# A change to a kernel

A Trainium2 kernel in raw Bass. Each change is traced through the code before it is run; then its result is given, and at the end why.

## The inputs

From the reference program:

~~~python
kernel_name = 'mk_conv_preact_d1_conv_nchw256_r4_664ca6'
_drawn_inputs = setup_inputs
def setup_inputs(seed: int=0):
    np.random.seed(seed)
    _w = jnp.asarray
    def _rec_inputs():
        import jax
        import jax.numpy as jnp
        _gk = jax.random.key(seed)
        x = -0.0003929 + 0.9999 * jax.random.normal(jax.random.fold_in(_gk, 1), (16, 64, 16, 16), jnp.float32)
        return x
    x = _rec_inputs()
    def _L0_conv_setup():
        import jax, jax.numpy as jnp
        import numpy as np
        HEADS = 8
        DIM_HEAD = 16
        DIM = 64
        HIDDEN = HEADS * DIM_HEAD
        EPS = 1e-05
        def group_norm(x, w, b, groups, eps=EPS):
            B, C, H, W = x.shape
            xg = x.reshape(B, groups, C // groups, H, W)
            mu = xg.mean(axis=(2, 3, 4), keepdims=True)
            var = xg.var(axis=(2, 3, 4), keepdims=True)
            xg = (xg - mu) * jax.lax.rsqrt(var + eps)
            x = xg.reshape(B, C, H, W)
            return x * w[None, :, None, None] + b[None, :, None, None]
        key = jax.random.key(seed)
        ks = jax.random.split(key, 4)
        B, H, W = (16, 16, 16)
        x = jax.random.normal(ks[0], (B, DIM, H, W), dtype=jnp.float32)
        qkv_w = jax.random.normal(ks[1], (3 * HIDDEN, DIM), dtype=jnp.float32) * 0.02
        qkv_b = jnp.zeros((3 * HIDDEN,), dtype=jnp.float32)
        out_w = jax.random.normal(ks[2], (DIM, HIDDEN), dtype=jnp.float32) * 0.02
        out_b = jnp.zeros((DIM,), dtype=jnp.float32)
        gn1_w = jnp.ones((DIM,), dtype=jnp.float32)
        gn1_b = jnp.zeros((DIM,), dtype=jnp.float32)
        gn2_w = jnp.ones((DIM,), dtype=jnp.float32)
        gn2_b = jnp.zeros((DIM,), dtype=jnp.float32)
        return {'x': x, 'gn1_w': gn1_w, 'gn1_b': gn1_b, 'qkv_w': qkv_w, 'qkv_b': qkv_b, 'out_w': out_w, 'out_b': out_b, 'gn2_w': gn2_w, 'gn2_b': gn2_b}
    _L0_conv_all = _L0_conv_setup()
    _L0_conv_in = {k: v for k, v in _L0_conv_all.items() if k in ('gn1_w', 'gn1_b', 'qkv_w', 'qkv_b', 'out_w', 'out_b', 'gn2_w', 'gn2_b')}
    del _L0_conv_all
    return {'x': x, 'L0_conv_gn1_w': _L0_conv_in['gn1_w'], 'L0_conv_gn1_b': _L0_conv_in['gn1_b'], 'L0_conv_qkv_w': _L0_conv_in['qkv_w'], 'L0_conv_qkv_b': _L0_conv_in['qkv_b'], 'L0_conv_out_w': _L0_conv_in['out_w'], 'L0_conv_out_b': _L0_conv_in['out_b'], 'L0_conv_gn2_w': _L0_conv_in['gn2_w'], 'L0_conv_gn2_b': _L0_conv_in['gn2_b']}
def setup_inputs(seed=0):
    import zlib
    import numpy as np
    out = dict(_drawn_inputs(seed))
    spreads = {'L0_conv_gn1_w': (1.0, 0.6),
     'L0_conv_gn1_b': (0.0, 0.507),
     'L0_conv_qkv_b': (0.0, 0.1),
     'L0_conv_out_b': (0.0, 0.1),
     'L0_conv_gn2_w': (1.0, 0.2),
     'L0_conv_gn2_b': (0.0, 0.1)}
    factors = {'L0_conv_qkv_w': 3.233}
    for name, (base, spread) in spreads.items():
        noise = np.random.default_rng([zlib.crc32(name.encode()), seed]).standard_normal(out[name].shape)
        drawn = base * np.exp(spread * noise) if base else spread * noise
        out[name] = jnp.asarray(drawn.astype(out[name].dtype))
    for name, factor in factors.items():
        out[name] = (out[name] * factor).astype(out[name].dtype)
    return out
~~~

## The kernel

This version passes the check below. Parts that the changes do not touch are left out, as marked.

~~~python
import numpy as np
import concourse.bass as bass
import concourse.mybir as mybir
from contextlib import ExitStack
F32 = mybir.dt.float32
F32R = mybir.dt.float32r
ALU = mybir.AluOpType
ACT = mybir.ActivationFunctionType
AX = mybir.AxisListType
IMAGES, CHANNELS, SIDE = 16, 64, 16
PIX = SIDE * SIDE
HEADS, DIM = 8, 16
HIDDEN = HEADS * DIM
PAIRS = IMAGES // 2
P = 2 * CHANNELS
CHUNKS = PIX // 128
BLOCKS = 2 * CHUNKS
GROUPS = 32
GROUP_CH = CHANNELS // GROUPS
EPS = 1e-5
QSCALE = DIM ** -0.5
GROUPED = ((0, 1), (1, 2), (2, 4), (4, 8))
DMA = 16
GN1_W, GN1_B, OUT_B, GN2_W, GN2_B, LOW_ROW, PARAMS = range(7)
TILE = 64
TILES = HIDDEN // TILE
CENTER, AVG_IMAGE, MATRICES = slice(0, P), slice(P, 2 * P), 2 * P + TILE
HEAD_MASK = slice(2 * P, 2 * P + TILE)
Q, KV = slice(0, HIDDEN), slice(HIDDEN, 3 * HIDDEN)
FOLDS = CHANNELS + 1
IMAGE_SIZE = CHANNELS * PIX
EARLY = 2
WARM = (7, 3, 2, 3)
def attention_kernel(nc, x, params, weights, b_qkv, matrices, out):
    ctx = ExitStack()
    with ctx:
        def sb(name, shape, dt=F32):
            return ctx.enter_context(nc.sbuf_tensor(name, shape, dt))
        def sem(name):
            return ctx.enter_context(nc.semaphore(name))
        def bank(name, shape):
            return ctx.enter_context(nc.psum_tensor(name, shape, F32))
        x_sb = sb("x_sb", [P, PAIRS, PIX])
        par_avg = sb("par_avg", [P, PARAMS + P])
        par, avg_group = par_avg[:, 0:PARAMS], par_avg[:, PARAMS:PARAMS + P]
        mats = sb("mats", [P, MATRICES])
        w_all = sb("w_all", [P, 3 * HIDDEN + FOLDS])
        w_f, wo_sb = w_all[:, 0:3 * HIDDEN], w_all[:, 3 * HIDDEN:]
        brow = sb("brow", [P, 3 * HIDDEN])
        bhigh = sb("bhigh", [P, 3 * HIDDEN], F32R)
        bsplit = sb("bsplit", [P, 3 * HIDDEN], F32R)
        ones = sb("ones", [P, 512], F32R)
        scales = sb("scales", [P, 512], F32R)
        xstat = sb("xstat", [P, PAIRS, 6])
        xmv = sb("xmv", [P, PAIRS, 2])
        dev = sb("dev", [P, PAIRS])
        dev2 = sb("dev2", [P, PAIRS])
        gvar = sb("gvar", [P, PAIRS])
        minus_mean_x = sb("minus_mean_x", [P, PAIRS])
        scaled_mean = sb("scaled_mean", [P, PAIRS])
        pow_in = sb("pow_in", [P, 2, PAIRS])
        rstd = sb("rstd", [P, 2, PAIRS])
        minus_half = sb("minus_half", [P, PAIRS])
        coef_a = sb("coef_a", [P, PAIRS])
        mean_a = sb("mean_a", [P, PAIRS])
        coef_b = sb("coef_b", [P, PAIRS])
# ... lines 67 to 84 left out
        obc = sb("obc", [P, 1])
# ... lines 86 to 93 left out
        res = sb("res", [P, PAIRS, PIX])
        kv_ps = [bank(f"kv_ps{u}", [128, 2, CHUNKS, 2, HEADS, DIM]) for u in range(2)]
        q_ps = bank("q_ps", [128, 2, 2, PIX])
        o_ps = [bank(f"o_ps{u}", [128, 512]) for u in range(2)]
        MEAN, VAR = PIX + 2 * TILE, PIX + 2 * TILE + 1
        AVG, OBC = 512 - 2 * PAIRS, 512 - 2 * PAIRS - 1
        gavg_banks = (o_ps[0], o_ps[1]) * 2
        x_in = [sem(f"x_in{n}") for n in range(len(GROUPED))]
        par_in, mats_in, w_in, b_in = (sem(n) for n in ("par_in", "mats_in", "w_in", "b_in"))
        half_ready, b_zero, ones_ready, scales_ready = sem("half_ready"), sem("b_zero"), sem("ones_ready"), sem("scales_ready")
        w_ready, bhigh_ready, b_ready = sem("w_ready"), sem("bhigh_ready"), sem("b_ready")
        wsum_step, wsum_ready = sem("wsum_step"), sem("wsum_ready")
        obc_ready = sem("obc_ready")
        xstat_ready, xmv_ready, gavg_done = sem("xstat_ready"), sem("xmv_ready"), sem("gavg_done")
        dev_ready, dev2_ready, gvar_ready = sem("dev_ready"), sem("dev2_ready"), sem("gvar_ready")
        mean_x_ready, scaled_ready = sem("mean_x_ready"), sem("scaled_ready")
        pow_ready, rstd_ready, mean_a_ready = sem("pow_ready"), sem("rstd_ready"), sem("mean_a_ready")
        pow0_ready, rstd0_ready, mean_r_ready = sem("pow0_ready"), sem("rstd0_ready"), sem("mean_r_ready")
        coef_ready, rest_ready = sem("coef_ready"), sem("rest_ready")
# ... lines 113 to 126 left out
        def rows(image):
            return slice(image * CHANNELS, (image + 1) * CHANNELS)
        def folded(image):
            return slice(image * FOLDS, (image + 1) * FOLDS)
        def context_of(r):
            return o_ps[r][:, PIX:PIX + 2 * TILE].rearrange("p (i d) -> p i d", i=2)
        def there(p):
            return 0 <= p < PAIRS
        def wait(eng, semaphore, value):
            if value > 0:
                eng.wait_ge(semaphore, value)
        def group_of(p):
            return next(g for g, (a, b) in enumerate(GROUPED) if p < b)
        def of(tensor, p):
            return tensor[:, p:p + 1]
        block = ctx.enter_context(nc.Block())
        @block.sync
        def _(sp):
            x_pair = x.rearrange("(p b) c n -> p (b c) n", b=2)
            o_pair = out.rearrange("(p b) c n -> p (b c) n", b=2)
            for n, (a, b) in enumerate(GROUPED):
                sp.dma_start(x_sb[:, a:b, :], x_pair[a:b].rearrange("p c n -> c p n")).then_inc(x_in[n], DMA)
            for p in range(PAIRS):
                sp.wait_ge(res_ready, p + 1)
                sp.dma_start(o_pair[p], res[:, p, :]).then_inc(stored, DMA)
            sp.wait_ge(stored, DMA * PAIRS)
        @block.gpsimd
        def _(pool):
            nc.gpsimd.memset(minus_half[:], -0.5).then_inc(half_ready, 1)
            nc.gpsimd.memset(scales[:].bitcast(F32), QSCALE).then_inc(scales_ready, 1)
            def group_rstd(g):
                a, b = GROUPED[g]
                pool.wait_ge(pow_ready, g + 1)
                nc.gpsimd.tensor_tensor(rstd[:, 1, a:b], pow_in[:, 1, a:b], minus_half[:, a:b],
                                        ALU.pow).then_inc(rstd_ready, 1)
            def residual_rstd():
                pool.wait_ge(pow0_ready, 1)
                nc.gpsimd.tensor_tensor(rstd[:, 0, :], pow_in[:, 0, :], minus_half[:],
                                        ALU.pow).then_inc(rstd0_ready, 1)
            def key_sums(p):
                if not 0 <= p < PAIRS - 1:
                    return
                r = p % 2
                pool.wait_ge(kexp_ready, p + 1)
                wait(pool, tree_step, 3 * p)
                e = ek[:, r, :].rearrange("p (g d) -> p g d", d=DIM)
                nc.gpsimd.tensor_tensor(tree[:], e[:, :, 0:8], e[:, :, 8:16], ALU.add).then_inc(tree_step, 1)
                pool.wait_ge(tree_step, 3 * p + 1)
                nc.gpsimd.tensor_tensor(tree2[:], tree[:, :, 0:4], tree[:, :, 4:8],
                                        ALU.add).then_inc(tree_step, 1)
                pool.wait_ge(tree_step, 3 * p + 2)
                wait(pool, ksum_ready, p)
                nc.gpsimd.tensor_tensor(tree3[:], tree2[:, :, 0:2], tree2[:, :, 2:4],
                                        ALU.add).then_inc(tree_step, 1)
                pool.wait_ge(tree_step, 3 * p + 3)
                wait(pool, rks_ready, p - 1)
                nc.gpsimd.tensor_tensor(ks[:, r, :], tree3[:, :, 0], tree3[:, :, 1],
                                        ALU.add).then_inc(ksum_ready, 1)
            def gn2_scale(p):
                if not there(p):
                    return
                r = p % 2
                pool.wait_ge(ve_ready, p + 1)
                wait(pool, coef_o_ready, p - 1)
                nc.gpsimd.tensor_tensor(orstd[:, r:r + 1], ve[:, r:r + 1], minus_half[:, 0:1],
                                        ALU.pow).then_inc(gn2_ready, 1)
            def residual(p):
                if not there(p):
                    return
                pool.wait_ge(rest_ready, 1)
                nc.gpsimd.tensor_scalar(skip[:, p, :], x_sb[:, p, :], of(coef_p, p), of(rest0, p),
                                        ALU.mult, ALU.add).then_inc(skip_ready, 1)
            pool.wait_ge(half_ready, 1)
            group_rstd(0)
            group_rstd(1)
            key_sums(0)
            group_rstd(2)
            key_sums(1)
            group_rstd(3)
            residual_rstd()
            key_sums(2)
            for i in range(3, PAIRS):
                residual(i - 3)
                gn2_scale(i - 3)
                key_sums(i)
            residual(PAIRS - 3)
            gn2_scale(PAIRS - 3)
            residual(PAIRS - 2)
            residual(PAIRS - 1)
            gn2_scale(PAIRS - 2)
            gn2_scale(PAIRS - 1)
        @block.scalar
        def _(act):
            act.dma_start(par_avg[:], params).then_inc(par_in, DMA)
            act.dma_start(w_all[:, 0:3 * HIDDEN + CHANNELS], weights).then_inc(w_in, DMA)
            act.wait_ge(b_zero, 1)
            act.dma_start(brow[0:97:32, :], b_qkv).then_inc(b_in, DMA)
            act.dma_start(mats[:], matrices).then_inc(mats_in, DMA)
            act.preload_act_table(ACT.Exp)
            def bias_high():
                act.wait_ge(b_in, DMA)
                nc.scalar.activation(bhigh[:], brow[:], ACT.Copy).then_inc(bhigh_ready, 1)
            def affine(p):
                if not EARLY <= p < PAIRS:
                    return
                act.wait_ge(coef_ready, group_of(p) + 1)
                for image in range(2):
                    wait(act, kv_done[image], p - 1)
                    wait(act, q_done[image], p - 1)
                nc.scalar.activation(xn[:, p % 2, :], x_sb[:, p, :], ACT.Identity, bias=of(coef_b, p),
                                     scale=of(coef_a, p)).then_inc(xn_ready[p % 2], 1)
            def key_exp(p):
                if not there(p):
                    return
                r = p % 2
                act.wait_ge(ksub_ready, p + 1)
                nc.scalar.activation(ek[:, r, :], ek[:, r, :], ACT.Exp).then_inc(kexp_ready, 1)
            def query_exp(p):
                if not there(p):
                    return
                r = p % 2
                act.wait_ge(qmax_ready, p + 1)
                wait(act, out_done, p - 1)
                wait(act, rq_ready, p - 1)
                for image in range(2):
                    last = nc.scalar.activation(eq[:, r, image, :], q_ps[:, image, 0, :], ACT.Exp,
                                                bias=nqmax[:, r, image:image + 1],
                                                accum_out=qs[:, r, image:image + 1])
                last.then_inc(qexp_ready, 1)
            def fold_copy(p):
                if not there(p):
                    return
                r = p % 2
                act.wait_ge(fold_done, 2 * TILES * (p + 1))
                act.wait_ge(rq_ready, p + 1)
                wait(act, out_done, p - 1)
                for image in range(2):
                    last = nc.scalar.activation(fold[:, r, image, :], o_ps[r][:, folded(image)],
                                                ACT.Copy, scale=rq[:, r, image:image + 1])
                last.then_inc(fold_ready, 1)
            def squares(p):
                if not there(p):
                    return
                r = p % 2
                act.wait_ge(out_done, p + 1)
                act.wait_ge(nb_ready, p + 1)
                wait(act, var_done, p - 1)
                nc.scalar.activation(osq[:], o_ps[r][:, 0:PIX], ACT.Square, bias=of(nb, r),
                                     accum_out=of(ssq, r)).then_inc(ssq_ready, 1)
            def centred(p):
                if not there(p):
                    return
                r = p % 2
                wait(act, res_ready, p - 1)
                nc.scalar.activation(oc[:, r, :], o_ps[r][:, 0:PIX], ACT.Identity,
                                     bias=of(nb, r)).then_inc(oc_ready, 1)
            bias_high()
            key_exp(0)
# ... lines 285 to 296 left out
            squares(PAIRS - 1)
            centred(PAIRS - 1)
        @block.tensor
        def _(pe):
            def warm_up(count, to):
                for n in range(count):
                    nc.tensor.matmul(to, ones[:, 0:128], ones[:], start=True, stop=True,
                                     skip_group_check=True)
            def group_average(g):
                a, b = GROUPED[g]
                pe.wait_ge(xmv_ready, g + 1)
                wait(pe, pow_ready, g - 1)
                ins = nc.tensor.matmul(gavg_banks[g][:, AVG:AVG + 2 * (b - a)], avg_group,
                                       xmv[:, a:b, :], start=True, stop=True, skip_group_check=True)
                if g == 2:
                    pe.wait_ge(mats_in, DMA)
                    ins = nc.tensor.matmul(gavg_banks[g][:, OBC:OBC + 1], mats[:, CENTER],
                                           par[:, OUT_B:OUT_B + 1], start=True, stop=True,
                                           skip_group_check=True)
                ins.then_inc(gavg_done, 1)
            def first_bias():
                pe.wait_ge(b_in, DMA)
                for image in range(2):
                    one = slice(image * CHANNELS, image * CHANNELS + 32)
                    nc.tensor.matmul(kv_ps[0][:, image, :, :, :, :], ones[one, 0:128].bitcast(F32),
                                     brow[one, KV].unsqueeze(1).broadcast_to([32, CHUNKS, 2 * HIDDEN]),
                                     start=True, stop=False, skip_group_check=True)
            def bias(p):
                r = p % 2
                wait(pe, vs_ready, p - 1)
                pe.wait_ge(b_ready, 1)
                for image in range(2):
                    nc.tensor.matmul(kv_ps[r][:, image, :, :, :, :], ones[rows(image), 0:128],
                                     bsplit[rows(image), KV].unsqueeze(1).broadcast_to(
                                         [CHANNELS, CHUNKS, 2 * HIDDEN]),
                                     start=True, stop=False, skip_group_check=True)
            def keys_values(p):
                if not there(p):
                    return
                r = p % 2
                pe.wait_ge(xn_ready[r], p // 2 + 1)
                for chunk in range(CHUNKS):
                    for image in range(2):
                        ins = nc.tensor.matmul(kv_ps[r][:, image, chunk, :, :, :],
                                               xn[rows(image), r, chunk * 128:(chunk + 1) * 128],
                                               w_f[rows(image), KV], start=False, stop=(chunk == CHUNKS - 1),
                                               skip_group_check=True)
                        if chunk == CHUNKS - 1:
                            ins.then_inc(kv_done[image], 1)
            def queries(p):
                if not there(p):
                    return
                r = p % 2
                wait(pe, qexp_ready, p)
                pe.wait_ge(b_ready, 1)
                pe.wait_ge(w_ready, 1)
                pe.wait_ge(scales_ready, 1)
                for image in range(2):
                    nc.tensor.matmul(q_ps[:, image, 0, :], bsplit[rows(image), Q], scales[rows(image), 0:PIX],
                                     start=True, stop=False, skip_group_check=True)
                for image in range(2):
                    nc.tensor.matmul(q_ps[:, image, 0, :], w_f[rows(image), Q], xn[rows(image), r, :],
                                     start=False, stop=True, skip_group_check=True).then_inc(q_done[image], 1)
            def context(p):
                if not there(p):
                    return
                r = p % 2
                pe.wait_ge(vs_ready, p + 1)
                wait(pe, ve_ready, p - 1)
                if p < 2:
                    pe.wait_ge(pow_ready, p + 3)
                    pe.wait_ge(obc_ready, 1)
                for image in range(2):
                    for chunk in range(CHUNKS):
                        for t in range(TILES):
                            part = slice(t * TILE, (t + 1) * TILE)
                            blk = (image * CHUNKS + chunk) * HIDDEN
                            cols = slice(blk + t * TILE, blk + (t + 1) * TILE)
                            ins = nc.tensor.matmul(context_of(r)[part, image, :], vs[:, r, cols], ek[:, r, cols],
                                                   start=(image == 0 and chunk == 0), stop=(chunk == CHUNKS - 1),
                                                   skip_group_check=True)
                            if image == 1 and chunk == CHUNKS - 1:
                                ins.then_inc(ctx_done, 1)
            def folds(p):
                if not there(p):
                    return
                pe.wait_ge(ctxm_ready, p + 1)
                wait(pe, wsum_ready, 1)
                for image in range(2):
                    for t in range(TILES):
                        part = slice(t * TILE, (t + 1) * TILE)
                        nc.tensor.matmul(o_ps[p % 2][part, folded(image)], ctxm[part, image, :], wo_sb[part, :],
                                         start=(image == 0), stop=True,
                                         skip_group_check=True).then_inc(fold_done, 1)
            def means(p):
                if not there(p):
                    return
                r = p % 2
                pe.wait_ge(fold_ready, p + 1)
                for image in range(2):
                    nc.tensor.matmul(o_ps[r][rows(image), MEAN:MEAN + 1],
                                           qs[:, r, image:image + 1].broadcast_to([HIDDEN, CHANNELS]),
                                           fold[:, r, image, CHANNELS:FOLDS], start=True, stop=True,
                                           skip_group_check=True)
            def outputs(p):
                if not there(p):
                    return
                r = p % 2
                pe.wait_ge(fold_ready, p + 1)
                pe.wait_ge(qexp_ready, p + 1)
                for image in range(2):
                    ins = nc.tensor.matmul(o_ps[r][rows(image), 0:PIX], fold[:, r, image, 0:CHANNELS],
                                           eq[:, r, image, :], start=True, stop=True, skip_group_check=True)
                ins.then_inc(out_done, 1)
            def variance(p):
                if not there(p):
                    return
                r = p % 2
                pe.wait_ge(ssq_ready, p + 1)
                pe.wait_ge(oc_ready, p + 1)
                nc.tensor.matmul(o_ps[r][:, VAR:VAR + 1], mats[:, AVG_IMAGE], of(ssq, r),
                                 start=True, stop=True, skip_group_check=True).then_inc(var_done, 1)
            early = kv_ps[1][:, 0, :, :, :, :]
            pe.wait_ge(ones_ready, 1)
            warm_up(WARM[0], early)
            pe.wait_ge(par_in, DMA)
            group_average(0)
            first_bias()
            warm_up(WARM[1], early)
            group_average(1)
            pe.wait_ge(w_in, DMA)
            keys_values(0)
            queries(0)
            warm_up(WARM[2], early)
            bias(1)
            keys_values(1)
            warm_up(WARM[3], o_ps[1][:])
            group_average(2)
            for i in range(1, PAIRS + 1):
                if i < PAIRS:
                    queries(i)
                if i == 2:
                    group_average(3)
                folds(i - 2)
                means(i - 2)
                outputs(i - 2)
                if i + 1 < PAIRS:
                    bias(i + 1)
                    keys_values(i + 1)
                variance(i - 2)
                context(i - 1)
            folds(PAIRS - 1)
            means(PAIRS - 1)
            outputs(PAIRS - 1)
            variance(PAIRS - 1)
        @block.vector
        def _(dve):
            nc.vector.memset(ones[:].bitcast(F32), 1.0).then_inc(ones_ready, 1)
            nc.vector.memset(brow[:], 0.0).then_inc(b_zero, 1)
            def raw_stats(p):
                dve.wait_ge(x_in[group_of(p)], DMA)
                nc.vector.bn_stats(xstat[:, p, :], x_sb[:, p, :]).then_inc(xstat_ready, 1)
            def channel_moments(g):
                a, b = GROUPED[g]
                for p in range(a, b):
                    dve.wait_ge(xstat_ready, p + 1)
                    ins = nc.vector.bn_aggr(xmv[:, p, :], xstat[:, p, :])
                ins.then_inc(xmv_ready, 1)
            def group_variance(g):
                a, b = GROUPED[g]
                avg = gavg_banks[g][:, AVG:AVG + 2 * (b - a)].rearrange("p (a t) -> p a t", t=2)
                dve.wait_ge(gavg_done, g + 1)
                nc.vector.tensor_tensor(dev[:, a:b], xmv[:, a:b, 0], avg[:, :, 0],
                                        ALU.subtract).then_inc(dev_ready, 1)
                nc.vector.tensor_scalar(minus_mean_x[:, a:b], avg[:, :, 0], -1.0, None,
                                        ALU.mult).then_inc(mean_x_ready, 1)
                dve.wait_ge(dev_ready, g + 1)
                nc.vector.tensor_tensor(dev2[:, a:b], dev[:, a:b], dev[:, a:b],
                                        ALU.mult).then_inc(dev2_ready, 1)
                dve.wait_ge(mean_x_ready, g + 1)
                dve.wait_ge(par_in, DMA)
                nc.vector.tensor_scalar(scaled_mean[:, a:b], minus_mean_x[:, a:b], par[:, GN1_W:GN1_W + 1],
                                        None, ALU.mult).then_inc(scaled_ready, 1)
                dve.wait_ge(dev2_ready, g + 1)
                nc.vector.tensor_tensor(gvar[:, a:b], dev2[:, a:b], avg[:, :, 1],
                                        ALU.add).then_inc(gvar_ready, 1)
                dve.wait_ge(gvar_ready, g + 1)
                nc.vector.tensor_scalar(pow_in[:, 1, a:b], gvar[:, a:b], 1.0 + EPS, EPS * EPS,
                                        ALU.mult, ALU.add).then_inc(pow_ready, 1)
            def group_coefficients(g):
                a, b = GROUPED[g]
                dve.wait_ge(rstd_ready, g + 1)
                dve.wait_ge(scaled_ready, g + 1)
                nc.vector.tensor_tensor(mean_a[:, a:b], rstd[:, 1, a:b], scaled_mean[:, a:b],
                                        ALU.mult).then_inc(mean_a_ready, 1)
                nc.vector.tensor_scalar(coef_a[:, a:b], rstd[:, 1, a:b], par[:, GN1_W:GN1_W + 1], None,
                                        ALU.mult)
                dve.wait_ge(mean_a_ready, g + 1)
                nc.vector.tensor_scalar(coef_b[:, a:b], mean_a[:, a:b], par[:, GN1_B:GN1_B + 1], None,
                                        ALU.add).then_inc(coef_ready, 1)
            def residual_variance():
                nc.vector.tensor_scalar(pow_in[:, 0, :], gvar[:], EPS, None, ALU.add).then_inc(pow0_ready, 1)
            def residual_coefficients():
                dve.wait_ge(rstd0_ready, 1)
                nc.vector.tensor_tensor(mean_r[:], rstd[:, 0, :], minus_mean_x[:],
                                        ALU.mult).then_inc(mean_r_ready, 1)
                nc.vector.tensor_scalar(coef_p[:], rstd[:, 0, :], 1.0, None, ALU.add)
                dve.wait_ge(mean_r_ready, 1)
                nc.vector.tensor_scalar(rest0[:], mean_r[:], par[:, GN2_B:GN2_B + 1], None,
                                        ALU.add).then_inc(rest_ready, 1)
            def affine(p):
                dve.wait_ge(coef_ready, group_of(p) + 1)
                nc.vector.tensor_scalar(xn[:, p, :], x_sb[:, p, :], of(coef_a, p), of(coef_b, p), ALU.mult,
                                        ALU.add).then_inc(xn_ready[p], 1)
            def prepare_weights():
                dve.wait_ge(w_in, DMA)
                nc.vector.tensor_scalar(w_f[:, Q], w_f[:, Q], QSCALE, None, ALU.mult).then_inc(w_ready, 1)
            def sum_output_weights():
                nc.vector.tensor_reduce(wo_sb[:, CHANNELS:FOLDS], wo_sb[:, 0:CHANNELS], AX.X,
                                        ALU.add).then_inc(wsum_step, 1)
            def mean_output_weights():
                dve.wait_ge(wsum_step, 1)
                nc.vector.tensor_scalar(wo_sb[:, CHANNELS:FOLDS], wo_sb[:, CHANNELS:FOLDS], 1.0 / IMAGE_SIZE,
                                        None, ALU.mult).then_inc(wsum_ready, 1)
            def prepare_bias():
                dve.wait_ge(bhigh_ready, 1)
                nc.vector.scalar_tensor_tensor(out=bsplit[:], in0=bhigh[:].bitcast(F32),
                                               scalar=par[:, LOW_ROW:LOW_ROW + 1], in1=brow[:],
                                               op0=ALU.mult, op1=ALU.add).then_inc(b_ready, 1)
            def spread(t):
                return t.rearrange("p (b g) -> p b g", b=BLOCKS).unsqueeze(3).broadcast_to(
                    [128, BLOCKS, HEADS, DIM])
            def per_head(t):
                return t.rearrange("p (b g d) -> p b g d", b=BLOCKS, g=HEADS)
            def half_of(p, n):
                return kv_ps[p % 2][:].rearrange("p i c t g d -> p (i c) t g d")[:, :, n, :, :]
            def key_max(p):
                if not there(p):
                    return
                for image in range(2):
                    dve.wait_ge(kv_done[image], p + 1)
                wait(dve, ksub_ready, p)
                nc.vector.tensor_reduce(kmx[:], half_of(p, 0), AX.X, ALU.max).then_inc(kmax_ready, 1)
            def key_shift(p):
                if not there(p):
                    return
                r = p % 2
                dve.wait_ge(kmax_ready, p + 1)
                wait(dve, ctx_done, TILES * (p - 1))
                nc.vector.tensor_tensor(per_head(ek[:, r, :]), half_of(p, 0), spread(kmx[:]),
                                        ALU.subtract).then_inc(ksub_ready, 1)
            def query_max(p):
                if not there(p):
                    return
                for image in range(2):
                    dve.wait_ge(q_done[image], p + 1)
                wait(dve, qexp_ready, p - 1)
                nc.vector.tensor_reduce(nqmax[:, p % 2, :], q_ps[:, :, 0, :], AX.X, ALU.max,
                                        negate=True).then_inc(qmax_ready, 1)
            def key_norm(p):
                if not there(p):
                    return
                dve.wait_ge(ksum_ready, p + 1)
                wait(dve, vs_ready, p)
                nc.vector.reciprocal(rks[:], ks[:, p % 2, :]).then_inc(rks_ready, 1)
            def last_key_sums():
                p = PAIRS - 1
                dve.wait_ge(kexp_ready, p + 1)
                dve.wait_ge(rks_ready, p - 1)
                nc.vector.tensor_reduce(ks[:, p % 2, :], ek[:, p % 2, :].rearrange("p (g d) -> p g d", d=DIM),
                                        AX.X, ALU.add).then_inc(ksum_ready, 1)
            def scale_values(p):
                if not there(p):
                    return
                r = p % 2
                dve.wait_ge(rks_ready, p + 1)
                wait(dve, ctx_done, TILES * (p - 1))
                nc.vector.tensor_tensor(per_head(vs[:, r, :]), half_of(p, 1), spread(rks[:]),
                                        ALU.mult).then_inc(vs_ready, 1)
            def mask_context(p):
                if not there(p):
                    return
                r = p % 2
                dve.wait_ge(qexp_ready, p + 1)
                wait(dve, fold_ready, p - 1)
                nc.vector.reciprocal(rq[:, r, :], qs[:, r, :]).then_inc(rq_ready, 1)
                dve.wait_ge(ctx_done, TILES * (p + 1))
                wait(dve, fold_done, 2 * TILES * p)
                nc.vector.tensor_tensor(ctxm[:], context_of(r),
                                        mats[:, HEAD_MASK].unsqueeze(1).broadcast_to([P, 2, TILE]),
                                        ALU.mult).then_inc(ctxm_ready, 1)
            def output_bias():
                dve.wait_ge(gavg_done, 3)
                nc.vector.tensor_copy(obc[:], gavg_banks[2][:, OBC:OBC + 1]).then_inc(obc_ready, 1)
            def minus_mean(p):
                if not there(p):
                    return
                r = p % 2
                wait(dve, obc_ready, 1)
                dve.wait_ge(out_done, p + 1)
                wait(dve, oc_ready, p - 1)
                nc.vector.tensor_tensor(of(nb, r), obc[:], o_ps[r][:, MEAN:MEAN + 1],
                                        ALU.subtract).then_inc(nb_ready, 1)
            def variance_eps(p):
                if not there(p):
                    return
                r = p % 2
                dve.wait_ge(var_done, p + 1)
                wait(dve, gn2_ready, p - 1)
                nc.vector.tensor_scalar(of(ve, r), o_ps[r][:, VAR:VAR + 1], 1.0 / PIX, EPS, ALU.mult,
                                        ALU.add).then_inc(ve_ready, 1)
            def output_scale(p):
                if not there(p):
                    return
                r = p % 2
                dve.wait_ge(gn2_ready, p + 1)
                nc.vector.tensor_scalar(of(coef_o, r), of(orstd, r), par[:, GN2_W:GN2_W + 1], None,
                                        ALU.mult).then_inc(coef_o_ready, 1)
            def finish(p):
                if not there(p):
                    return
                r = p % 2
                dve.wait_ge(coef_o_ready, p + 1)
                dve.wait_ge(oc_ready, p + 1)
                dve.wait_ge(skip_ready, p + 1)
                nc.vector.scalar_tensor_tensor(out=res[:, p, :], in0=oc[:, r, :], scalar=of(coef_o, r),
                                               in1=skip[:, p, :], op0=ALU.mult,
                                               op1=ALU.add).then_inc(res_ready, 1)
            raw_stats(0)
            channel_moments(0)
            group_variance(0)
            raw_stats(1)
            channel_moments(1)
            group_coefficients(0)
            affine(0)
            group_variance(1)
            prepare_weights()
            prepare_bias()
            key_max(0)
            group_coefficients(1)
            affine(1)
            key_shift(0)
            query_max(0)
            raw_stats(2)
            raw_stats(3)
            channel_moments(2)
            key_max(1)
            group_variance(2)
            output_bias()
            key_shift(1)
            key_norm(0)
            group_coefficients(2)
            scale_values(0)
            query_max(1)
            sum_output_weights()
            for p in range(4, PAIRS):
                raw_stats(p)
            channel_moments(3)
            mean_output_weights()
            for i in range(2, PAIRS):
                key_max(i)
                if i == 2:
                    group_variance(3)
                    residual_variance()
                variance_eps(i - 3)
                mask_context(i - 2)
                key_shift(i)
                key_norm(i - 1)
                scale_values(i - 1)
                if i == 2:
                    group_coefficients(3)
                minus_mean(i - 2)
                query_max(i)
                if i == 2:
                    residual_coefficients()
                if i < PAIRS - 1:
                    output_scale(i - 3)
                    finish(i - 3)
            last_key_sums()
            variance_eps(PAIRS - 3)
            key_norm(PAIRS - 1)
            scale_values(PAIRS - 1)
            mask_context(PAIRS - 2)
            output_scale(PAIRS - 4)
            finish(PAIRS - 4)
            minus_mean(PAIRS - 2)
            mask_context(PAIRS - 1)
            output_scale(PAIRS - 3)
            finish(PAIRS - 3)
            variance_eps(PAIRS - 2)
            minus_mean(PAIRS - 1)
            output_scale(PAIRS - 2)
            finish(PAIRS - 2)
# ... lines 690 to 692 left out
def kernel(**inputs):
# ... lines 694 to 701 left out
    image = (c[:, None] // CHANNELS == c[None, :] // CHANNELS) / CHANNELS
# ... lines 703 to 712 left out
    args = [nc.dram_tensor(n + "_dram", a.shape, mybir.dt.from_np(a.dtype), kind="ExternalInput").ap()
            for n, a in data.items()]
    out = nc.dram_tensor("out_dram", (IMAGES, CHANNELS, PIX), F32, kind="ExternalOutput").ap()
# ... lines 716 to 719 left out
~~~

## The check

Each version is built for the chip and then run in the instruction-level simulator with its race detector on. The run must end, and the outputs must be finite and agree with the reference within bounds. A version can fail by a data race, a semaphore race, a deadlock, NaN or inf, wrong values, a read of memory that it has not written, or a refusal by the build. The simulator fills memory that was never written with NaN and refuses most reads of bytes that still belong to an earlier tile. The race detector takes semaphore waits and drains, with what follows from them, as order. Queue order serves between TensorE's matmuls and transposes, except in the row-tile case below; on another engine it does not order a compute instruction's write after an earlier compute instruction's read, whatever the distance. It also counts as data races, when nothing orders them, two engines on one PSUM bank and 32-partition quadrant, reads included; two matmuls from different row tiles of one tiling mode into one bank and quadrant; and two Pool instructions in which different Q7 cores both read or both write the same 16 partitions, the cores being counted from each operand's start partition. A wait on an engine's compute instruction covers its earlier compute instructions. Most reads of SBUF or PSUM bytes last written under another tensor's name are refused, padding included.

## Change 1, to the kernel above

~~~diff
--- before.py
+++ after.py
@@ -19,7 +19,8 @@
 GROUP_CH = CHANNELS // GROUPS
 EPS = 1e-5
 QSCALE = DIM ** -0.5
-GROUPED = ((0, 1), (1, 2), (2, 4), (4, 8))
+GROUPED = ((0, 1), (1, 4), (4, 8))
+LAST = len(GROUPED) - 1
 DMA = 16
 GN1_W, GN1_B, OUT_B, GN2_W, GN2_B, LOW_ROW, PARAMS = range(7)
 TILE = 64
@@ -30,7 +31,7 @@
 FOLDS = CHANNELS + 1
 IMAGE_SIZE = CHANNELS * PIX
 EARLY = 2
-WARM = (7, 3, 2, 3)
+WARM = (7, 4, 7, 4)
 def attention_kernel(nc, x, params, weights, b_qkv, matrices, out):
     ctx = ExitStack()
     with ctx:
@@ -49,8 +50,8 @@
         brow = sb("brow", [P, 3 * HIDDEN])
         bhigh = sb("bhigh", [P, 3 * HIDDEN], F32R)
         bsplit = sb("bsplit", [P, 3 * HIDDEN], F32R)
-        ones = sb("ones", [P, 512], F32R)
-        scales = sb("scales", [P, 512], F32R)
+        ones = sb("ones", [P, 128], F32R)
+        scales = sb("scales", [P, PIX], F32R)
         xstat = sb("xstat", [P, PAIRS, 6])
         xmv = sb("xmv", [P, PAIRS, 2])
         dev = sb("dev", [P, PAIRS])
@@ -97,7 +98,7 @@
         o_ps = [bank(f"o_ps{u}", [128, 512]) for u in range(2)]
         MEAN, VAR = PIX + 2 * TILE, PIX + 2 * TILE + 1
         AVG, OBC = 512 - 2 * PAIRS, 512 - 2 * PAIRS - 1
-        gavg_banks = (o_ps[0], o_ps[1]) * 2
+        gavg_banks = (o_ps[0], o_ps[1], o_ps[0])
         x_in = [sem(f"x_in{n}") for n in range(len(GROUPED))]
         par_in, mats_in, w_in, b_in = (sem(n) for n in ("par_in", "mats_in", "w_in", "b_in"))
         half_ready, b_zero, ones_ready, scales_ready = sem("half_ready"), sem("b_zero"), sem("ones_ready"), sem("scales_ready")
@@ -146,12 +147,15 @@
             o_pair = out.rearrange("(p b) c n -> p (b c) n", b=2)
             for n, (a, b) in enumerate(GROUPED):
                 sp.dma_start(x_sb[:, a:b, :], x_pair[a:b].rearrange("p c n -> c p n")).then_inc(x_in[n], DMA)
+                if n == 0:
+                    sp.dma_start(w_all[:, 0:3 * HIDDEN + CHANNELS], weights).then_inc(w_in, DMA)
             for p in range(PAIRS):
                 sp.wait_ge(res_ready, p + 1)
                 sp.dma_start(o_pair[p], res[:, p, :]).then_inc(stored, DMA)
             sp.wait_ge(stored, DMA * PAIRS)
         @block.gpsimd
         def _(pool):
+            nc.gpsimd.memset(brow[:], 0.0).then_inc(b_zero, 1)
             nc.gpsimd.memset(minus_half[:], -0.5).then_inc(half_ready, 1)
             nc.gpsimd.memset(scales[:].bitcast(F32), QSCALE).then_inc(scales_ready, 1)
             def group_rstd(g):
@@ -200,17 +204,16 @@
             group_rstd(0)
             group_rstd(1)
             key_sums(0)
+            key_sums(1)
+            key_sums(2)
             group_rstd(2)
-            key_sums(1)
-            group_rstd(3)
             residual_rstd()
-            key_sums(2)
             for i in range(3, PAIRS):
-                residual(i - 3)
                 gn2_scale(i - 3)
                 key_sums(i)
+                residual(i - 3)
+            gn2_scale(PAIRS - 3)
             residual(PAIRS - 3)
-            gn2_scale(PAIRS - 3)
             residual(PAIRS - 2)
             residual(PAIRS - 1)
             gn2_scale(PAIRS - 2)
@@ -218,7 +221,6 @@
         @block.scalar
         def _(act):
             act.dma_start(par_avg[:], params).then_inc(par_in, DMA)
-            act.dma_start(w_all[:, 0:3 * HIDDEN + CHANNELS], weights).then_inc(w_in, DMA)
             act.wait_ge(b_zero, 1)
             act.dma_start(brow[0:97:32, :], b_qkv).then_inc(b_in, DMA)
             act.dma_start(mats[:], matrices).then_inc(mats_in, DMA)
@@ -300,33 +302,26 @@
         def _(pe):
             def warm_up(count, to):
                 for n in range(count):
-                    nc.tensor.matmul(to, ones[:, 0:128], ones[:], start=True, stop=True,
-                                     skip_group_check=True)
+                    nc.tensor.matmul(to, ones[:], ones[:].unsqueeze(1).broadcast_to([P, 4, 128]),
+                                     start=True, stop=True, skip_group_check=True)
             def group_average(g):
                 a, b = GROUPED[g]
                 pe.wait_ge(xmv_ready, g + 1)
                 wait(pe, pow_ready, g - 1)
                 ins = nc.tensor.matmul(gavg_banks[g][:, AVG:AVG + 2 * (b - a)], avg_group,
                                        xmv[:, a:b, :], start=True, stop=True, skip_group_check=True)
-                if g == 2:
+                if g == 1:
                     pe.wait_ge(mats_in, DMA)
                     ins = nc.tensor.matmul(gavg_banks[g][:, OBC:OBC + 1], mats[:, CENTER],
                                            par[:, OUT_B:OUT_B + 1], start=True, stop=True,
                                            skip_group_check=True)
                 ins.then_inc(gavg_done, 1)
-            def first_bias():
-                pe.wait_ge(b_in, DMA)
-                for image in range(2):
-                    one = slice(image * CHANNELS, image * CHANNELS + 32)
-                    nc.tensor.matmul(kv_ps[0][:, image, :, :, :, :], ones[one, 0:128].bitcast(F32),
-                                     brow[one, KV].unsqueeze(1).broadcast_to([32, CHUNKS, 2 * HIDDEN]),
-                                     start=True, stop=False, skip_group_check=True)
             def bias(p):
                 r = p % 2
                 wait(pe, vs_ready, p - 1)
                 pe.wait_ge(b_ready, 1)
                 for image in range(2):
-                    nc.tensor.matmul(kv_ps[r][:, image, :, :, :, :], ones[rows(image), 0:128],
+                    nc.tensor.matmul(kv_ps[r][:, image, :, :, :, :], ones[rows(image), :],
                                      bsplit[rows(image), KV].unsqueeze(1).broadcast_to(
                                          [CHANNELS, CHUNKS, 2 * HIDDEN]),
                                      start=True, stop=False, skip_group_check=True)
@@ -364,7 +359,7 @@
                 pe.wait_ge(vs_ready, p + 1)
                 wait(pe, ve_ready, p - 1)
                 if p < 2:
-                    pe.wait_ge(pow_ready, p + 3)
+                    pe.wait_ge(pow_ready, 3 - p)
                     pe.wait_ge(obc_ready, 1)
                 for image in range(2):
                     for chunk in range(CHUNKS):
@@ -421,29 +416,29 @@
             warm_up(WARM[0], early)
             pe.wait_ge(par_in, DMA)
             group_average(0)
-            first_bias()
             warm_up(WARM[1], early)
-            group_average(1)
+            bias(0)
             pe.wait_ge(w_in, DMA)
             keys_values(0)
+            group_average(1)
             queries(0)
             warm_up(WARM[2], early)
             bias(1)
             keys_values(1)
-            warm_up(WARM[3], o_ps[1][:])
-            group_average(2)
+            queries(1)
+            warm_up(WARM[3], o_ps[0][:])
             for i in range(1, PAIRS + 1):
-                if i < PAIRS:
+                folds(i - 2)
+                if 2 <= i < PAIRS:
                     queries(i)
-                if i == 2:
-                    group_average(3)
-                folds(i - 2)
                 means(i - 2)
                 outputs(i - 2)
                 if i + 1 < PAIRS:
                     bias(i + 1)
                     keys_values(i + 1)
                 variance(i - 2)
+                if i == 1:
+                    group_average(2)
                 context(i - 1)
             folds(PAIRS - 1)
             means(PAIRS - 1)
@@ -452,7 +447,6 @@
         @block.vector
         def _(dve):
             nc.vector.memset(ones[:].bitcast(F32), 1.0).then_inc(ones_ready, 1)
-            nc.vector.memset(brow[:], 0.0).then_inc(b_zero, 1)
             def raw_stats(p):
                 dve.wait_ge(x_in[group_of(p)], DMA)
                 nc.vector.bn_stats(xstat[:, p, :], x_sb[:, p, :]).then_inc(xstat_ready, 1)
@@ -471,29 +465,40 @@
                 nc.vector.tensor_scalar(minus_mean_x[:, a:b], avg[:, :, 0], -1.0, None,
                                         ALU.mult).then_inc(mean_x_ready, 1)
                 dve.wait_ge(dev_ready, g + 1)
-                nc.vector.tensor_tensor(dev2[:, a:b], dev[:, a:b], dev[:, a:b],
-                                        ALU.mult).then_inc(dev2_ready, 1)
+                if b - a == 1:
+                    nc.vector.tensor_scalar(gvar[:, a:b], dev[:, a:b], dev[:, a:b], avg[:, 0, 1:2], ALU.mult,
+                                            ALU.add).then_inc(gvar_ready, 1)
+                else:
+                    nc.vector.tensor_tensor(dev2[:, a:b], dev[:, a:b], dev[:, a:b],
+                                            ALU.mult).then_inc(dev2_ready, 1)
+                    dve.wait_ge(dev2_ready, g)
+                    nc.vector.tensor_tensor(gvar[:, a:b], dev2[:, a:b], avg[:, :, 1],
+                                            ALU.add).then_inc(gvar_ready, 1)
+                dve.wait_ge(gvar_ready, g + 1)
+                nc.vector.tensor_scalar(pow_in[:, 1, a:b], gvar[:, a:b], 1.0 + EPS, EPS * EPS,
+                                        ALU.mult, ALU.add).then_inc(pow_ready, 1)
                 dve.wait_ge(mean_x_ready, g + 1)
                 dve.wait_ge(par_in, DMA)
                 nc.vector.tensor_scalar(scaled_mean[:, a:b], minus_mean_x[:, a:b], par[:, GN1_W:GN1_W + 1],
                                         None, ALU.mult).then_inc(scaled_ready, 1)
-                dve.wait_ge(dev2_ready, g + 1)
-                nc.vector.tensor_tensor(gvar[:, a:b], dev2[:, a:b], avg[:, :, 1],
-                                        ALU.add).then_inc(gvar_ready, 1)
-                dve.wait_ge(gvar_ready, g + 1)
-                nc.vector.tensor_scalar(pow_in[:, 1, a:b], gvar[:, a:b], 1.0 + EPS, EPS * EPS,
-                                        ALU.mult, ALU.add).then_inc(pow_ready, 1)
             def group_coefficients(g):
                 a, b = GROUPED[g]
                 dve.wait_ge(rstd_ready, g + 1)
                 dve.wait_ge(scaled_ready, g + 1)
-                nc.vector.tensor_tensor(mean_a[:, a:b], rstd[:, 1, a:b], scaled_mean[:, a:b],
-                                        ALU.mult).then_inc(mean_a_ready, 1)
-                nc.vector.tensor_scalar(coef_a[:, a:b], rstd[:, 1, a:b], par[:, GN1_W:GN1_W + 1], None,
-                                        ALU.mult)
-                dve.wait_ge(mean_a_ready, g + 1)
-                nc.vector.tensor_scalar(coef_b[:, a:b], mean_a[:, a:b], par[:, GN1_B:GN1_B + 1], None,
-                                        ALU.add).then_inc(coef_ready, 1)
+                if b - a == 1:
+                    nc.vector.tensor_scalar(coef_a[:, a:b], rstd[:, 1, a:b], par[:, GN1_W:GN1_W + 1], None,
+                                            ALU.mult)
+                    nc.vector.tensor_scalar(coef_b[:, a:b], rstd[:, 1, a:b], scaled_mean[:, a:b],
+                                            par[:, GN1_B:GN1_B + 1], ALU.mult,
+                                            ALU.add).then_inc(coef_ready, 1)
+                else:
+                    nc.vector.tensor_tensor(mean_a[:, a:b], rstd[:, 1, a:b], scaled_mean[:, a:b],
+                                            ALU.mult).then_inc(mean_a_ready, 1)
+                    nc.vector.tensor_scalar(coef_a[:, a:b], rstd[:, 1, a:b], par[:, GN1_W:GN1_W + 1], None,
+                                            ALU.mult)
+                    dve.wait_ge(mean_a_ready, g)
+                    nc.vector.tensor_scalar(coef_b[:, a:b], mean_a[:, a:b], par[:, GN1_B:GN1_B + 1], None,
+                                            ALU.add).then_inc(coef_ready, 1)
             def residual_variance():
                 nc.vector.tensor_scalar(pow_in[:, 0, :], gvar[:], EPS, None, ALU.add).then_inc(pow0_ready, 1)
             def residual_coefficients():
@@ -573,21 +578,25 @@
                 wait(dve, ctx_done, TILES * (p - 1))
                 nc.vector.tensor_tensor(per_head(vs[:, r, :]), half_of(p, 1), spread(rks[:]),
                                         ALU.mult).then_inc(vs_ready, 1)
-            def mask_context(p):
+            def query_norm(p):
                 if not there(p):
                     return
                 r = p % 2
                 dve.wait_ge(qexp_ready, p + 1)
                 wait(dve, fold_ready, p - 1)
                 nc.vector.reciprocal(rq[:, r, :], qs[:, r, :]).then_inc(rq_ready, 1)
+            def mask_context(p):
+                if not there(p):
+                    return
+                r = p % 2
                 dve.wait_ge(ctx_done, TILES * (p + 1))
                 wait(dve, fold_done, 2 * TILES * p)
                 nc.vector.tensor_tensor(ctxm[:], context_of(r),
                                         mats[:, HEAD_MASK].unsqueeze(1).broadcast_to([P, 2, TILE]),
                                         ALU.mult).then_inc(ctxm_ready, 1)
             def output_bias():
-                dve.wait_ge(gavg_done, 3)
-                nc.vector.tensor_copy(obc[:], gavg_banks[2][:, OBC:OBC + 1]).then_inc(obc_ready, 1)
+                dve.wait_ge(gavg_done, 2)
+                nc.vector.tensor_copy(obc[:], gavg_banks[1][:, OBC:OBC + 1]).then_inc(obc_ready, 1)
             def minus_mean(p):
                 if not there(p):
                     return
@@ -625,49 +634,48 @@
             raw_stats(0)
             channel_moments(0)
             group_variance(0)
-            raw_stats(1)
-            channel_moments(1)
+            prepare_bias()
             group_coefficients(0)
             affine(0)
+            for p in range(1, 4):
+                raw_stats(p)
+            channel_moments(1)
+            prepare_weights()
+            key_max(0)
             group_variance(1)
-            prepare_weights()
-            prepare_bias()
-            key_max(0)
+            key_shift(0)
             group_coefficients(1)
             affine(1)
-            key_shift(0)
             query_max(0)
-            raw_stats(2)
-            raw_stats(3)
-            channel_moments(2)
+            output_bias()
+            sum_output_weights()
+            raw_stats(4)
+            mean_output_weights()
             key_max(1)
-            group_variance(2)
-            output_bias()
             key_shift(1)
             key_norm(0)
-            group_coefficients(2)
             scale_values(0)
             query_max(1)
-            sum_output_weights()
-            for p in range(4, PAIRS):
+            for p in range(5, PAIRS):
                 raw_stats(p)
-            channel_moments(3)
-            mean_output_weights()
+            channel_moments(2)
+            query_norm(0)
             for i in range(2, PAIRS):
                 key_max(i)
-                if i == 2:
-                    group_variance(3)
-                    residual_variance()
                 variance_eps(i - 3)
                 mask_context(i - 2)
+                if i == 3:
+                    group_coefficients(2)
                 key_shift(i)
                 key_norm(i - 1)
                 scale_values(i - 1)
-                if i == 2:
-                    group_coefficients(3)
                 minus_mean(i - 2)
                 query_max(i)
+                query_norm(i - 1)
                 if i == 2:
+                    group_variance(2)
+                    residual_variance()
+                if i == 3:
                     residual_coefficients()
                 if i < PAIRS - 1:
                     output_scale(i - 3)
@@ -680,6 +688,7 @@
             output_scale(PAIRS - 4)
             finish(PAIRS - 4)
             minus_mean(PAIRS - 2)
+            query_norm(PAIRS - 1)
             mask_context(PAIRS - 1)
             output_scale(PAIRS - 3)
             finish(PAIRS - 3)
~~~

### Trace

1. Hunks in order.
 - `GROUPED` drops to three groups (0,1), (1,4), (4,8). `LAST` = 2 is new, and `WARM` changes.
 - `ones` becomes [128,128] and `scales` [128,256].
 - `gavg_banks` becomes o_ps[0], o_ps[1], o_ps[0].
 - The weights DMA (`w_in`) moves from the ACT queue to the SP queue.
 - The `brow` memset (`b_zero`) moves from DVE to Pool.
 - Pool order: key_sums(1) and key_sums(2) now precede group_rstd(2), and the residuals move later.
 - `warm_up` broadcasts `ones`. The OBC matmul moves to group 1. `first_bias` goes and bias(0) replaces it.
 - `context` waits `pow_ready` at `3 - p`. The PE order changes.
 - `group_variance` and `group_coefficients` get a one-pair form using pointer scalars.
 - `query_norm` is split from `mask_context`. `output_bias` waits for 2. The DVE order changes, with group_variance(2) placed in the loop at i == 2.

2. Groups and input semaphores. `group_of(p)` gives 0; 1,1,1; 2,2,2,2. `x_in` has three semaphores and three DMAs, each adding 16 to its own. Statistics of pair 4 wait on x_in[2]. These counts agree.

3. `ones` and `scales`. Does any reader exceed the new widths? `bias` reads all 128 columns of `ones`, `queries` reads `scales[rows(image), 0:PIX]` = 256, and `warm_up` broadcasts [128,4,128] = 512 moving columns into one bank. Every printed read stays inside.

4. `brow`. Pool zeroes it and increments `b_zero`. ACT executes `act.wait_ge(b_zero, 1)` before the b_qkv DMA. `bias_high` waits `b_in`, and `prepare_bias` waits `bhigh_ready`, so the memset, the DMA and both reads form a chain. bias(0) waits `b_ready`, which replaces the removed `pe.wait_ge(b_in, DMA)` transitively.

5. Weights. `w_in` has one producer, now on SP. PE waits `w_in` before keys_values(0), and DVE waits it inside `prepare_weights`, which scales only Q. keys_values reads KV, so it does not overlap; queries waits `w_ready`. Sound.

6. Does the one-pair form break later counts? For g = 0 no `dev2_ready` increment is made. g = 1 makes the first and waits `dev2_ready, g` = 1; g = 2 makes the second and waits 2. `mean_a_ready` behaves alike. The new g = 0 `gvar` reads `dev` after `dev_ready` 1, with a PSUM pointer scalar `avg[:, 0, 1:2]`. Both pointer scalars are fp32, as the Trainium skill's page on DVE scalar operands requires. The unincremented `coef_a` precedes `coef_b` on DVE, whose increment covers it.

7. Banks. group_average(0) writes o_ps[0]. group_variance(0) reads it before affine(0), and keys_values(0) on PE waits xn_ready[0] = 1, so the later warm_up into o_ps[0] is ordered after those reads. group_average(1) writes o_ps[1] and includes OBC; its single increment follows the second matmul. `output_bias` waits `gavg_done` 2. No later PE write to o_ps[1] comes before context(1), which has the `obc_ready` wait.

8. PE prefix. After keys_values(1), queries(1) waits qexp_ready 1. That needs query_max(0), which DVE issues after affine(1) and which needs q_done 1 from queries(0). queries(0) needs only `w_ready`, `b_ready` and `scales_ready`, and all arrive. At i = 1 the PE skips folds(-1), runs bias(2) (vs_ready 1 from scale_values(0)), keys_values(2), then group_average(2), then context(0). group_average(2) waits xmv_ready 3 from channel_moments(2), which DVE issues before the loop, and pow_ready 1. It completes with gavg_done = 3.

9. context(0): `pe.wait_ge(vs_ready, 1)` is met by scale_values(0). Then p < 2 gives `pe.wait_ge(pow_ready, 3 - p)` = 3. Which instruction makes the third `pow_ready` increment? Each group_variance makes one. group_variance(0) and group_variance(1) stand in the straight-line DVE part, so the count there is 2. The third is group_variance(2), called only in the loop at i == 2.

10. Where does DVE stand by then? Trip i = 2 runs in this order: key_max(2), variance_eps(-1) (returns), mask_context(0), key_shift(2), key_norm(1), scale_values(1), minus_mean(0), query_max(2), query_norm(1), and only then `if i == 2: group_variance(2)`. mask_context(0) executes `dve.wait_ge(ctx_done, TILES * (p + 1))` = 2.

11. Who increments `ctx_done`? Only `context`, at image == 1 and the last chunk, once per tile, so 2 per pair. The first two come from context(0), which sits at the PE queue head waiting for pow_ready 3. The cycle is: DVE mask_context(0) needs ctx_done 2, that needs PE context(0), that needs pow_ready 3, and that needs group_variance(2) behind mask_context(0) on DVE.

12. Can anything else break it? Another `pow_ready` increment would be required; the printed code has only the one in group_variance, on the DVE queue. The PSUM page of the Trainium skill calls the VectorE queue strict FIFO, so group_variance(2) cannot pass the blocked wait. The PE likewise does not run later matmuls past its semaphore wait. In the old code group_variance(3) preceded mask_context(0) in trip i = 2, so context(0)'s wait for 3 (p + 3) was met; the new order puts it after.

13. Do the engines reach that point? key_max(2) needs kv_done 3 from keys_values(2), which needs the ACT affine(2) with coef_ready 2, given by group_coefficients(1). The ACT call order is left out in part (lines 285 to 296). If ACT stalled earlier, that would also be a hang. Pool waits in key_sums(2) for kexp_ready 3, which needs key_shift(2), also behind mask_context(0), so Pool offers no way out.

14. Weighing. No printed line before the stop shows a race; the memset move, the o_ps[0] reuse and the skipped g = 0 increments are all ordered. The cycle between context(0) and mask_context(0) is certain on every schedule, so the expected result is a deadlock in the first context step.

Verdict before the run: it deadlocks (chance of passing: 3 in 100).

### Result

The version deadlocked.

~~~text
DeadlockException: Deadlock detected!
simulate(): machine quiescent with 6 timeline(s) still parked — deadlock:
  Core 0: PE waits for DVE, DVE waits for PE.
  Core 0: PE is stuck at I-455 (EventSemaphore, just before kernel.py:370): pow_ready (Sem125) is 2 and must be >= 3. DVE I-890 (TensorScalarPtr, kernel.py:478) would add 1, but comes 15 instructions after I-864, where DVE is stuck.
  Core 0: DVE is stuck at I-864 (TensorTensor, kernel.py:594): ctx_done (Sem149) is 0 and must be >= 2. PE I-462 (Matmult, kernel.py:370) would add 1, but comes 7 instructions after I-455, where PE is stuck; 15 more instructions would add to it.
  Core 0: SP is stuck at I-57 (DMACopy, kernel.py:154): res_ready (Sem162) is 0 and must be >= 1. DVE I-939 (TensorScalarPtr, kernel.py:631) would add 1, but comes 45 instructions after I-864, where DVE is stuck; 7 more instructions would add to it.
  Core 0: PL is stuck at I-102 (EventSemaphore, just before kernel.py:177): kexp_ready (Sem141) is 2 and must be >= 3. ACT I-234 (Activation, kernel.py:245) would add 1, but comes 3 instructions after I-230, where ACT is stuck; 5 more instructions would add to it.
  Core 0: ACT is stuck at I-230 (EventSemaphore, just before kernel.py:266): fold_done (Sem151) is 0 and must be >= 4. PE I-466 (Matmult, kernel.py:383) would add 1, but comes 10 instructions after I-455, where PE is stuck; 31 more instructions would add to it.
~~~

## Trying a fix

Steps 9 to 11 found it: PE I-455 is context(0) at `pow_ready` 2 of 3, DVE I-864 is mask_context(0) at `ctx_done` 0 of 2. The `o_ps[0]` reads justify that wait, so group_variance(2), source of I-890, must move ahead of mask_context(0).

~~~diff
--- before.py
+++ after.py
@@ -663,4 +663,7 @@
             for i in range(2, PAIRS):
                 key_max(i)
+                if i == 2:
+                    group_variance(2)
+                    residual_variance()
                 variance_eps(i - 3)
                 mask_context(i - 2)
@@ -673,7 +676,4 @@
                 query_max(i)
                 query_norm(i - 1)
-                if i == 2:
-                    group_variance(2)
-                    residual_variance()
                 if i == 3:
                     residual_coefficients()
~~~

After key_max(2), group_variance(2) needs only `gavg_done` 3, and group_average(2) precedes context(0) on PE. Its `pow_ready` increment then frees context(0), which still waits for the reads of `o_ps[0]`. No count or space total changes. The remaining risk is a hidden fault in trip 3: group_coefficients(2) now comes there, and the position of the ACT calls of affine(4) and squares(0) is left out. That weighs moderately against a likely pass. Chance of passing: 83 in 100.

The patched version passed the check.

The run confirms the order that step 11 lacked, and that the calls left out of the ACT listing, at which the forecast guessed, fit it; the patched version was not run on a chip. The patch cures the fault but gives up the late place of `group_variance(2)`. "must move ahead" is too strong: the wait rests on group 2's averages lying in `o_ps[0]`. Moving `residual_variance()` was not tested alone.

## Why change 1 failed

The rule comes from code and message: an increment queued behind a wait cannot help to satisfy it. Before the change, `group_variance(2)` stood ahead of the loop and `group_variance(3)` ahead of `mask_context(0)`. The Trainium skill's PSUM page calls the VectorE queue strict FIFO, so a chip would hang too (not run).

The trace in hindsight. Steps 9 to 11 decided it. Step 12 is false in its account of the old code, "group_variance(3) preceded mask_context(0) in trip i = 2, so context(0)'s wait for 3 (p + 3) was met". There the third increment came from `group_variance(2)`, called before the loop; `group_variance(3)` made the fourth, which served `context(1)`'s wait for 4. Step 6 states the pointer-scalar rule too narrowly: the two scalars need only share a dtype, and two fp32 scalars do. The first result settles step 13's doubt about the left-out ACT order: ACT waits for `fold_done` 4, which PE supplies only after the blocked `context(0)`. The patched version's pass shows that no second deadlock stood behind the first.

To carry over. When a change regroups work or moves the producer of a semaphore count later on its queue, recount each wait on that semaphore and check that no wait ahead of the producer depends, directly or through other engines, on an instruction that the waiting engine issues only after its wait. A wait on that engine's earlier work is safe if nothing that this work needs, directly or through other engines, comes behind the wait, as with `gavg_done` 3 in the patched `group_variance(2)`. Check also which bank the wait protects, since here the group's bank decided which `context` needed the third increment.
